# A change to a kernel

A Trainium2 kernel in raw Bass. Each change is traced through the code before it is run; then its result is given, and at the end why.

## The inputs

The reference program's inputs, by name, type and shape:

~~~text
x: float32 [8, 128, 128]
cond_1024: float32 [8, 128]
fside_Bx1x1024x16_0: float32 [8, 1, 128, 16]
L0_cond_router_W: float32 [256, 8]
L0_cond_router_bias: float32 [8]
L0_cond_w1: float32 [128, 256]
L0_cond_w3: float32 [128, 256]
L0_cond_w2: float32 [256, 128]
L0_cond_W1e: float32 [8, 128, 128]
L0_cond_W2e: float32 [8, 128, 128]
L0_ffn_router_w: float32 [8, 128]
L0_ffn_w1: float32 [128, 1536]
L0_ffn_w2: float32 [1536, 128]
L1_cond_W_z: float32 [128, 128]
L1_cond_U_z: float32 [128, 128]
L1_cond_C_z: float32 [128, 128]
L1_cond_b_z: float32 [128]
L1_cond_W_r: float32 [128, 128]
L1_cond_U_r: float32 [128, 128]
L1_cond_C_r: float32 [128, 128]
L1_cond_b_r: float32 [128]
L1_cond_W: float32 [128, 128]
L1_cond_U: float32 [128, 128]
L1_cond_C: float32 [128, 128]
L1_cond_b: float32 [128]
L1_ffn_W1: float32 [8, 128, 512]
L1_ffn_b1: float32 [8, 512]
L1_ffn_W2: float32 [8, 512, 128]
L1_ffn_b2: float32 [8, 128]
L1_ffn_gate_w: float32 [128, 8]
L1_ffn_gate_b: float32 [8]
L1_ffn_temperature: float32 []
L2_cond_W: float32 [128, 128]
L2_cond_fc_bias: float32 [128]
L2_ffn_gate_w: float32 [128, 8]
L2_ffn_gate_b: float32 [8]
L2_ffn_w1: float32 [8, 128, 512]
L2_ffn_b1: float32 [8, 512]
L2_ffn_w2: float32 [8, 512, 128]
L2_ffn_b2: float32 [8, 128]
L3_cond_Wx: float32 [128, 128]
L3_cond_Wh: float32 [128, 128]
L3_cond_b: float32 [128]
L3_ffn_P_w: float32 [64, 128]
L3_ffn_U1: float32 [12, 64]
L3_ffn_U2: float32 [12, 64]
L3_ffn_U3: float32 [12, 64]
L3_ffn_W1: float32 [12, 512, 128]
L3_ffn_W2: float32 [12, 128, 512]
L3_ffn_b2: float32 [12, 128]
~~~

## The kernel

This version passes the check below. Parts that the changes do not touch are left out, as marked.

~~~python
from contextlib import ExitStack
import concourse.bass as bass
from concourse import mybir
F32 = mybir.dt.float32
F32R = mybir.dt.float32r
ALU = mybir.AluOpType
ACT = mybir.ActivationFunctionType
AX = mybir.AxisListType
P = 128
B, T, D = 8, 128, 128
CT = 32
CHUNKS = T // CT
N = CT * B
TILES = N // P
E = 8
E3 = 12
NR3 = 3
F = 512
Q = F // P
R = 16
DA = 64
LU = E * Q // 2
# ... lines 23 to 30 left out
HOLD = 4
MID_SLOT = 7
REST_C = 4
GRU_SLOT = L0_UNITS.index(("F", 5, 0)) + 5
def layer_units(stream, k, first=0, last=LU):
    return [(stream, i, k) for i in range(first, last)]
UNITS = L0_UNITS[:-HOLD] + layer_units("A", 0) + L0_UNITS[-HOLD:]
# ... lines 38 to 41 left out
SLOTS = len(UNITS) + 2
AT = {u: n for n, u in enumerate(UNITS)}
A_START = AT["A", 0, 0]
C3 = AT["A", 0, CHUNKS - 1]
SIG_SLOT = [AT["C", 5, k] + 5 for k in range(CHUNKS)]
SIG_SLOT[2] = AT["C", 5, CHUNKS - 1] + 1
SIG_LATE = SIG_SLOT[1]
GELU_AGAIN = AT["F", 5, 1], A_START - 2
UP_HI_SLOTS = [8, 9] + [14 + e for e in range(E - 2)], [A_START + 4 + 2 * e for e in range(E)]
W1_SLOTS = [AT[stream, i, k] for k in (1, 2) for stream, i in zip("AAABBB", (7, 9, 11, 7, 9, 11))]
def unit(n):
    return UNITS[n] if 0 <= n < len(UNITS) else ("", 0, 0)
def fills_y(u):
    return u[0] in "CF" and u[:2] != ("C", 0) or u[0] in "AB" and u[1] % 2 == 1
DOWNS = [n for n, u in enumerate(UNITS) if fills_y(u)]
def gru_steps(n):
    if n >= A_START:
        return [n - A_START + CT] if n - A_START < (CHUNKS - 1) * CT else []
    return []
def beat(n, quarter):
    g = 4 * (n - GRU_SLOT) + quarter
    if not GRU_SLOT <= n < A_START or g // 3 >= CT or g % 3 == 2:
        return None, None
    return (g // 3, None) if g % 3 == 0 else (None, g // 3)
def rnn_steps(n):
    return [2 * (n - C3), 2 * (n - C3) + 1] if C3 <= n < C3 + CT else []
L3_ADDR, L3_SCORE, L3_DW, W2_SLOT = [C3 + CT // 2 + i for i in (0, 1, 9, 6)]
POOL_FIRST = [0, 1, 2, 4]
W2_LATE = 6
AHEAD = [C3 + CT - 4 + j for j in range(E3 // 2)]
def x_early(n):
    stream, i, k = unit(n)
    return [("logits0", k)] if (stream, i) == ("A", 0) else [("logits1", k)] if (stream, i) == ("B", 0) else []
def x_mid(n):
    names = [(name, unit(n - lag)[2]) for name, lag, place in (
        ("c", 4, ("C", 5)), ("f", 4, ("F", 5)), ("logits", 5, ("C", 5)), ("sum0", 3, ("A", LU - 1)),
        ("sum1", 3, ("B", LU - 1))) if unit(n - lag)[:2] == place]
    return names
def x_late(n):
    names = [("mid", m) for m in range(3) if n == MID_SLOT + m // 2]
    names += [("zp", unit(n - 3)[2])] if unit(n - 3)[:2] == ("A", LU - 1) else []
    names += [(name, 0) for name, slot in (("addr", L3_ADDR), ("score", L3_SCORE)) if slot == n]
    return names
X = []
# ... lines 86 to 88 left out
M_PRO, M_L3 = 2, 3
Y_L3 = 2 * E3 // 4
def m_of(*name):
    return M_PRO + X.index(name)
U0_L3 = len(UNITS)
Y0_L3 = len(DOWNS)
M0_L3 = M_PRO + len(X)
def routed(l, k):
    return 2 * k + l + 1 + ((l, k) == (1, CHUNKS - 1))
def at(start, n):
    return slice(start, start + n)
def made_by_act(n):
    return sum(stream in "FAB" or stream == "C" and i > 1 for stream, i, c in UNITS[:n + 1])
class OwnOrder:
    def __init__(self, engine, sem):
        self.engine, self.sem, self.n = engine, sem, 0
    def __call__(self, instruction):
        instruction.then_inc(self.sem, 1)
        self.n += 1
        self.engine.wait_ge(self.sem, self.n)
def adaln_ffn_program(nc, a, out):
    with ExitStack() as ctx:
        def sb(name, shape, dtype=F32, scope=ctx):
            return scope.enter_context(nc.sbuf_tensor(name, shape, dtype))
        def parts(name, shape):
            return sb(name + "_hi", shape, F32R), sb(name + "_lo", shape, F32R)
        def psum(name):
            return ctx.enter_context(nc.psum_tensor(name, [P, 512], F32))
        def sem(name):
            return ctx.enter_context(nc.semaphore(name))
# ... lines 119 to 144 left out
        h3 = sb("h3", [P, B + T * B])
        xT = h3[:, B:]
        x3 = sb("x3", [P, T * B])
# ... lines 148 to 155 left out
        acc_a = sb("acc_a", [P, TILES, D])
# ... lines 157 to 163 left out
        NG = TILES * NR3 * E3
# ... lines 165 to 214 left out
        l3_in, x3_c, addr = sb("l3_in", [P, N])[:, :], sb("x3_c", [P, N])[:, :], sb("addr", [DA, N])[:, :]
# ... lines 216 to 245 left out
        dw1 = nc.dram_tensor("dw1", (CHUNKS, E3, N), F32, kind="Internal").ap()
        U = [psum("U0"), psum("U1")]
        Y = [psum("Y0"), psum("Y1")]
        M = [psum("M0"), psum("M1")]
        ZR = psum("ZR")
        HH = psum("HH")
# ... lines 252 to 259 left out
        m_full, m_free = sem("m_full"), sem("m_free")
# ... lines 261 to 278 left out
        rnn_pre, rnn_h = sem("rnn_pre"), sem("rnn_h")
        l3_consts, l3_ready, out_done = sem("l3_consts"), sem("l3_ready"), sem("out_done")
# ... lines 281 to 323 left out
        FIRST, SMALL, LATE = len(first_loads), len(small_loads) + len(address_loads), len(late_loads)
        def low_of(j):
            return (scaled_all, POOL_FIRST.index(j) + 1) if j in POOL_FIRST else (scaled_odd, (j - 1) // 2)
        def bank_of(*name):
            return M[m_of(*name) % 2]
        block = ctx.enter_context(nc.Block())
        @block.sync
        def _(sp):
# ... lines 332 to 361 left out
            def spread_weights(c):
                sp.wait_ge(comb_ready, 2 * CHUNKS + c + (c > 0))
                for b in range(P // 32):
                    sp.dma_start(dw1[c, :, :].rearrange("e (i b t) -> e i b t", i=TILES, t=32)[:, :, b, :],
                                 turned[at(b * 32, E3), :, :]).then_inc(dw_stored, 16)
                sp.wait_ge(dw_stored, 16 * (P // 32) * (c + 1))
                if c:
                    sp.wait_ge(weighted_full, c * (E3 // 2))
                else:
                    sp.wait_ge(u_full, AT["B", 0, CHUNKS - 1] + 1)
                sp.dma_start(l3_bc[:, :, :].rearrange("p e n -> p (e n)"),
                             dw1[c, :, :].rearrange("e n -> (e n)").unsqueeze(0).to_broadcast([P, N * E3])).then_inc(dw_loaded, 16)
            spread_weights(0)
            for c in range(CHUNKS):
                if c < CHUNKS - 1:
                    spread_weights(c + 1)
                for i in range(TILES):
                    sp.wait_ge(y_free, Y0_L3 + c * Y_L3 + (i + 1) * E3 // 4)
                    for b in range(P // CT):
                        sp.dma_start(out[i * (P // CT) + b, c * CT:(c + 1) * CT, :],
                                     acc_a[b * CT:(b + 1) * CT, i, :]).then_inc(out_done, 16)
            sp.wait_ge(out_done, CHUNKS * B * 16)
        @block.gpsimd
        def _(pool):
# ... lines 386 to 435 left out
            def gru_keep_of(step):
                h = h_gru[:, at((step - 1) % (2 * CT) * B, B)]
                if step:
                    pool.wait_ge(gru_h, step)
                pool.wait_ge(gru_gates, 2 * step + 2)
                own(nc.gpsimd.tensor_scalar(zh[:, :], zr_s[:, 0, :], -0.5, 0.5, ALU.mult, ALU.add))
                nc.gpsimd.tensor_tensor(out=keep[:, :], in0=zh[:, :], in1=h, op=ALU.mult).then_inc(gru_keep, 1)
# ... lines 443 to 447 left out
            def scaled_low(c, j):
                pool.wait_ge(scaled_hi, c * (E3 // 2) + j + 1)
                if c == 0:
                    pool.wait_ge(y_full, DOWNS.index(AT["B", 2 * j + 1, CHUNKS - 1]) + 1)
                source = weighted if c else l3_weighted
                nc.gpsimd.tensor_tensor(out=scaled[1][:, 2 * j:2 * j + 2, :].rearrange("p e n -> p (e n)"),
                                        in0=source[:, j % 2, :],
                                        in1=scaled[0][:, 2 * j:2 * j + 2, :].rearrange("p e n -> p (e n)"),
                                        op=ALU.subtract).then_inc(scaled_all, 1)
            def hidden_low(c, half):
                pool.wait_ge(l3_hid_hi, 2 * c + half + 1)
                nc.gpsimd.tensor_tensor(out=hid3[1][:, half, :], in0=gated[:, half, :], in1=hid3[0][:, half, :],
                                        op=ALU.subtract).then_inc(l3_hid_all, 1)
# ... lines 461 to 470 left out
        def _(sc):
            sc.wait_ge(ident_made, 1)
            nc.scalar.activation(table[:, :], ident[:, 0:1], ACT.Tanh)
            def load_small(loads):
                for dst, src in loads:
                    sc.dma_start(dst, src).then_inc(ld_small, 16)
            sc.wait_ge(zeros, 1)
            load_small(small_loads[:9])
            def sigmoid_c():
                sc.wait_ge(m_free, M_PRO)
                nc.scalar.activation(sig_a[:, 0:T * B // P * E], score[:, 0:T * B // P * E], ACT.Sigmoid).then_inc(l0_sig, 1)
            def mid_copies(n):
                if n == MID_SLOT + 1:
                    m = bank_of("mid", 0)
                    sc.wait_ge(m_full, m_of("mid", 0) + 1)
                    nc.scalar.activation(l2_uT[:, :], m[:, 0:P], ACT.Copy)
                    nc.scalar.activation(l2_wT[:, :], m[:, P:2 * P], ACT.Copy).then_inc(m_free, 1)
                if n == MID_SLOT + 2:
                    m = bank_of("mid", 2)
                    sc.wait_ge(m_full, m_of("mid", 2) + 1)
                    sc.wait_ge(m_free, m_of("mid", 1) + 1)
                    nc.scalar.activation(b1T[:, :], m[:, 0:2 * E * Q], ACT.Copy)
                    nc.scalar.activation(l3_pT[:, :], m[:, 128:128 + DA], ACT.Copy)
                    nc.scalar.activation(l3_uT[:, :], m[0:DA, 256:256 + NR3 * E3], ACT.Copy).then_inc(m_free, 1)
            def gru_gates_of(step):
                sc.wait_ge(gru_zr, 2 * step + 1)
                nc.scalar.activation(zr_s[:, 1, :], HH[:, at(step % CT * B, B)], ACT.Tanh, scale=0.5).then_inc(gru_gates, 1)
                sc.wait_ge(gru_zr, 2 * step + 2)
                nc.scalar.activation(zr_s[:, 0, :], ZR[:, at(step % CT * B, B)], ACT.Tanh, scale=0.5).then_inc(gru_gates, 1)
            def gru_cand_of(step):
                sc.wait_ge(gru_hh, step + 1)
                nc.scalar.activation(cand[:, :], HH[:, at(N + step % CT * B, B)], ACT.Tanh).then_inc(gru_cand, 1)
            def rnn_step(step):
                sc.wait_ge(rnn_pre, step + 1)
                nc.scalar.activation(h3[:, at((step + 1) * B, B)], ZR[:, at(step % CT * B, B)], ACT.Tanh,
                                     bias=rnn_b[:, 0:1]).then_inc(rnn_h, 1)
            def hidden(n):
                stream, i, k = unit(n)
                if (stream, i) == ("C", 1) or not stream:
                    return
                sc.wait_ge(u_full, n + 1)
                if (stream, i) == ("C", 0):
                    nc.scalar.activation(act[:, :], U[n % 2][:, :], ACT.Tanh, scale=0.5).then_inc(e_full, 1)
# ... lines 514 to 523 left out
            def square_l0(n):
                stream, i, k = unit(n)
                if stream == "F":
                    sc.wait_ge(relu_done, k * 6 + i + 1)
                    nc.scalar.activation(gated[:, n % 4, :], relu[:, i % 2, :], ACT.Square).then_inc(ga_full, 1)
            def sigmoid_l0(n):
                if n in SIG_SLOT:
                    sc.wait_ge(m_free, m_of("logits", SIG_SLOT.index(n)) + 1)
                    nc.scalar.activation(sig_a[:, 0:TILES * E], score[:, 0:TILES * E], ACT.Sigmoid).then_inc(l0_sig, 1)
            def table_of(func):
                nc.scalar.activation(table[:, :], ident[:, 0:1], func)
            def softmax_tanh(count, n, r=R12):
                sc.wait_ge(soft_gap, count)
                nc.scalar.activation(r[1][:, 0:n], r[5][:, 0:n], ACT.Tanh, scale=0.5).then_inc(soft_tanh, 1)
            def routing(n):
                for l, stream in enumerate("AB"):
                    if unit(n - 1)[:2] == (stream, 0):
                        softmax_tanh(routed(l, unit(n - 1)[2]), TILES * E)
                if n == L3_SCORE + 2:
                    softmax_tanh(2 * CHUNKS, TILES * NR3 * E3, R3)
            def l2_input(n):
                if unit(n - 4)[:2] == ("A", LU - 1):
                    k = unit(n - 4)[2]
                    sc.wait_ge(pre_full, k + 1)
                    nc.scalar.activation(l2_in[:, :], bank_of("zp", k)[:, 0:N], ACT.Gelu).then_inc(l2_gelu, 1)
            def up_high(n):
                for l in range(2):
                    if n not in UP_HI_SLOTS[l]:
                        continue
                    e = UP_HI_SLOTS[l].index(n)
                    if e == 0:
                        sc.wait_ge((ld_l1, ld_l2)[l], 16 * L12_LOADS)
                        if l == 1:
                            sc.wait_ge(y_full, DOWNS.index(AT["C", 5, CHUNKS - 1]) + 1)
                    nc.scalar.activation(up[l][0][:, e, :], (l1_up_raw, l2_up_raw)[l][:, e, :], ACT.Copy).then_inc(up_hi, 1)
            def scaled_first_high(j):
                sc.wait_ge(weighted_full, j + 1)
                sc.wait_ge(u_full, AT["B", 2 * j + 1, CHUNKS - 1] + 1)
                nc.scalar.activation(scaled[0][:, 2 * j:2 * j + 2, :].rearrange("p e n -> p (e n)"), l3_weighted[:, j % 2, :],
                                     ACT.Copy).then_inc(scaled_hi, 1)
            def l3_high(n):
                if n - 1 in AHEAD:
                    scaled_first_high(AHEAD.index(n - 1))
                if n in W1_SLOTS:
                    e = W1_SLOTS.index(n)
                    sc.wait_ge(w1_turned, e + 1)
                    nc.scalar.activation(l3_up[0][:, e, :], l3_up_turned[:, e, :], ACT.Copy).then_inc(w1_hi, 1)
                if 0 <= n - W2_SLOT < E3:
                    e = n - W2_SLOT
                    sc.wait_ge(w2_turned, e + 1)
                    nc.scalar.activation(l3_dn[0][:, e, :, :], l3_dn_turned[:, e, :, :], ACT.Copy).then_inc(w2_hi, 1)
            for n in range(A_START):
                for quarter in range(4):
# ... lines 577 to 592 left out
                        mid_copies(n)
                    if quarter == 2 and n != SIG_LATE:
                        hidden(n)
                    if quarter == 3 and n == 0:
                        load_small(small_loads[9:])
                    if quarter == 3 and n == 1:
                        sigmoid_c()
                    if quarter == 3 and n not in (SIG_LATE, SIG_SLOT[2]):
                        sigmoid_l0(n)
                    if quarter == 3 and n != SIG_LATE:
                        square_l0(n)
                    if quarter == 3:
                        up_high(n)
            for n in range(A_START, SLOTS):
                steps, rnn = gru_steps(n), rnn_steps(n)
                for step in steps:
                    gru_gates_of(step)
                    gru_cand_of(step)
                for step in rnn[:1]:
                    rnn_step(step)
                l2_input(n)
                hidden(n)
                l3_high(n - 1)
                for step in rnn[1:]:
                    rnn_step(step)
                sigmoid_l0(n)
                routing(n)
                square_l0(n)
                up_high(n)
            for n in range(SLOTS, AHEAD[-1] + 3):
                if n - 2 in AHEAD:
                    scaled_first_high(AHEAD.index(n - 2))
            def idle(*_):
                pass
            def scaled_high(c, j):
                sc.wait_ge(weighted_full, c * (E3 // 2) + j + 1)
                nc.scalar.activation(scaled[0][:, 2 * j:2 * j + 2, :].rearrange("p e n -> p (e n)"), weighted[:, j % 2, :],
                                     ACT.Copy).then_inc(scaled_hi, 1)
            def l3(c, step, route_next):
                for half in range(2):
                    for s in range(8):
                        step(half * 8 + s)
                    if half == 0 and route_next:
                        softmax_tanh(2 * CHUNKS + c + 2, TILES * NR3 * E3, R3)
                    sc.wait_ge(u_full, U0_L3 + c * 2 + half + 1)
                    sc.wait_ge(y_full, Y0_L3 + c * Y_L3)
                    nc.scalar.activation(gated[:, half, :], U[half][:, :], ACT.Gelu).then_inc(l3_hid, 1)
                    sc.wait_ge(l3_hid, 2 * c + half + 1)
                    nc.scalar.activation(hid3[0][:, half, :], gated[:, half, :], ACT.Copy).then_inc(l3_hid_hi, 1)
                n = 0
                for j in range(E3 // 2 + 1):
                    for q in range(4 if j < E3 // 2 else 0):
                        n += 1
                        if n % 3 != 0:
                            step(16 + n - n // 3 - 1)
                    if route_next and j:
                        scaled_high(c + 1, j - 1)
            for c in range(2):
                l3(c, lambda s, c=c: rnn_step((c + 2) * CT + s), True)
            l3(2, idle, True)
            l3(CHUNKS - 1, idle, False)
        @block.vector
        def _(dve):
            own = OwnOrder(dve, dve_own)
            v = nc.vector
            def tt(out, in0, in1, op):
                return v.tensor_tensor(out=out, in0=in0, in1=in1, op=op)
            def ts(out, in0, s1, op0, s2=None, op1=None):
                if op1 is None:
                    return v.tensor_scalar(out, in0, s1, None, op0)
                return v.tensor_scalar(out, in0, s1, s2, op0, op1)
            def stt(out, in0, scalar, in1, op0, op1):
                return v.scalar_tensor_tensor(out=out, in0=in0, scalar=scalar, in1=in1, op0=op0, op1=op1)
            def grp(t, g, n):
                return t[:, 0:g * n].rearrange("p (g n) -> p g n", g=g)
            def over(t, g, n):
                return t[:, 0:g].unsqueeze(2).to_broadcast([P, g, n])
            def by_tile(bank):
                return bank[:, 0:TILES * D].rearrange("p (i d) -> p i d", i=TILES)
            def rank_compare(scores, g, n, room, parts=range(3)):
                s = grp(scores, g, n)
                ca, cb = [t[:, 0:g * n * n].rearrange("p (g a b) -> p g a b", g=g, a=n) for t in room]
                other = s.unsqueeze(2).to_broadcast([P, g, n, n])
                mine = s.unsqueeze(3).to_broadcast([P, g, n, n])
                earlier = earlier8 if n == E else earlier12
                if 0 in parts:
                    own(tt(ca, other, mine, ALU.is_gt))
                if 1 in parts:
                    own(tt(cb, other, mine, ALU.is_equal))
                if 2 in parts:
                    own(tt(cb, cb, earlier[:, :, :].unsqueeze(1).to_broadcast([P, g, n, n]), ALU.mult))
            def rank_mask_top(g, n, k, room, r=R12, parts=range(2)):
                score, sig_a, sig_b, rank, mask, gap, top, den = r
                ca, cb = [t[:, 0:g * n * n].rearrange("p (g a b) -> p g a b", g=g, a=n) for t in room]
                if 0 in parts:
                    own(tt(ca, ca, cb, ALU.add))
                if 1 in parts:
                    own(v.tensor_reduce(out=grp(rank, g, n), in_=ca, axis=AX.X, op=ALU.add))
                    own(ts(mask[:, 0:g * n], rank[:, 0:g * n], k - 0.5, ALU.is_lt))
            def top_mask(scores, g, n, k, room):
                rank_compare(scores, g, n, room)
                rank_mask_top(g, n, k, room)
            def softmax_gaps(g, n, r=R12):
                score, sig_a, sig_b, rank, mask, gap, top, den = r
                own(v.tensor_reduce(out=top[:, 0:g], in_=grp(score, g, n), axis=AX.X, op=ALU.max))
                tt(grp(gap, g, n), grp(score, g, n), over(top, g, n), ALU.subtract).then_inc(soft_gap, 1)
            def softmax_terms(count, g, n, r=R12):
                m = g * n
                score, sig_a, sig_b, rank, mask, gap, top, den = r
                dve.wait_ge(soft_tanh, count)
                own(ts(sig_b[:, 0:m], sig_a[:, 0:m], -1.0, ALU.mult, 1.0, ALU.add))
                own(v.reciprocal(sig_b[:, 0:m], sig_b[:, 0:m]))
                own(stt(sig_a[:, 0:m], sig_a[:, 0:m], 1.0, sig_b[:, 0:m], ALU.add, ALU.mult))
# ... lines 706 to 718 left out
            def h_of(step):
                return h_gru[:, at(step % (2 * CT) * B, B)]
            def gru_reset(step):
                h = h_of(step - 1)
                dve.wait_ge(gru_gates, 2 * step + 1)
                if step:
                    dve.wait_ge(gru_h, step)
                stt(rh[:, :], zr_s[:, 1, :], 1.0, h, ALU.add, ALU.mult).then_inc(gru_rh, 1)
            def gru_update(step):
                dve.wait_ge(gru_cand, step + 1)
                dve.wait_ge(gru_keep, step + 1)
                own(stt(fresh[:, :], zr_s[:, 0, :], 1.0, cand[:, :], ALU.add, ALU.mult))
                stt(h_of(step), fresh[:, :], 0.5, keep[:, :], ALU.mult, ALU.add).then_inc(gru_h, 1)
            def split_l1(step):
                if step % CT not in (CT // 2 + 4, CT - 1):
                    return
                half = step % CT == CT - 1
                if half:
                    dve.wait_ge(gru_h, step + 1)
                src = h_gru[:, at(step // CT % 2 * N + half * (N // 2), N // 2)]
                cols = at(half * (N // 2), N // 2)
                own(v.tensor_copy(l1_x[0][:, cols], src))
                tt(l1_x[1][:, cols], src, l1_x[0][:, cols], ALU.subtract).then_inc(l1_split, 1)
            def x_part(i, steps):
                return v.tensor_copy(xT.rearrange("d (t b) -> d b t", b=B)[:, at(4 * i, 4), steps],
                                     Y[i][:, :].rearrange("d (b t) -> d b t", b=4)[:, :, steps])
# ... lines 745 to 747 left out
            for i in range(2):
                x_part(i, at(CT, T - CT)).then_inc(x_rest, 1)
            dve.wait_ge(m_full, 1)
            own(v.tensor_copy(condT[:, :], M[0][:, 0:B]))
            v.tensor_copy(cond_tok[:, :].rearrange("d (t b) -> d t b", b=B),
# ... lines 753 to 755 left out
            own(v.reciprocal(inv_temp[:, :], bc[:, 3 * E:]))
            v.tensor_copy(h3[:, 0:B], condT[:, :]).then_inc(set_up, 1)
            dve.wait_ge(consts, 5)
            GX = T * B // P
            SX = GX * E
            def scores_c():
                dve.wait_ge(m_full, M_PRO)
                own(v.tensor_copy(okay[:, :], M[1][:, SX:SX + E]))
                tt(grp(score, GX, E), grp(M[1], GX, E), okay[:, :].unsqueeze(1).to_broadcast([P, GX, E]), ALU.add).then_inc(m_free, 1)
# ... lines 765 to 806 left out
            S = TILES * E
            def f_router_compare(k):
                dve.wait_ge(l0_sig, k + 1)
                rank_compare(sig_a, TILES, E, (cmp_a, cmp_b))
            def f_router_weights(k, parts=range(3)):
                comb_b = comb_f[k % 2]
                if 0 in parts:
                    own(tt(comb_b[:, :], sig_a[:, 0:S], mask[:, 0:S], ALU.mult))
                    own(v.tensor_reduce(out=den[:, 0:TILES], in_=grp(comb_b, TILES, E), axis=AX.X, op=ALU.add))
                if 1 in parts:
                    own(ts(den[:, 0:TILES], den[:, 0:TILES], 1e-20, ALU.add))
                    own(v.reciprocal(den[:, 0:TILES], den[:, 0:TILES]))
                if 2 in parts:
                    own(tt(grp(comb_b, TILES, E), grp(comb_b, TILES, E), over(den, TILES, E), ALU.mult))
            PAIR = [((i * 2 + e2) * D, e2, i) for e2 in range(2) for i in range(TILES)]
            def finish(n):
                stream, i, k = unit(n)
                if (stream, i) == ("C", 0):
                    dve.wait_ge(e_full, k + 1)
                    stt(silu[:, :], act[:, :], 1.0, U[n % 2][:, :], ALU.add, ALU.mult).then_inc(silu_done, 1)
                if (stream, i) == ("C", 1):
                    dve.wait_ge(u_full, n + 1)
                    dve.wait_ge(silu_done, k + 1)
                    stt(gated[:, n % 4, :], silu[:, :], 0.5, U[n % 2][:, :], ALU.mult, ALU.mult).then_inc(gd_full, 1)
            def add_l0(n, part):
# ... lines 832 to 835 left out
                if (stream, i) == ("C", 1):
                    if part == 0:
                        dve.wait_ge(y_full, j + 1)
                        v.tensor_copy(acc_a[:, :, :], by_tile(Y[j % 2])).then_inc(y_free, 1)
                        dve.wait_ge(y_free, j + 1)
                elif stream == "C":
# ... lines 842 to 847 left out
            def taken(*name):
                dve.wait_ge(m_full, m_of(*name) + 1)
                return bank_of(*name)
            def later_set_up():
                m = taken("mid", 1)
                dve.wait_ge(m_free, m_of("mid", 0) + 1)
                tt(pair_bias[:, 0:3 * D], pair_bias[:, 0:3 * D], m[0:40, 0:3 * D], ALU.add).then_inc(m_free, 1)
# ... lines 855 to 867 left out
            def up_low(n):
                if n - 1 in UP_HI_SLOTS[1]:
                    e = UP_HI_SLOTS[1].index(n - 1)
                    dve.wait_ge(up_hi, E + e + 1)
                    tt(l2_up_lo[:, e, :], l2_up_raw[:, e, :], l2_up_hi[:, e, :], ALU.subtract).then_inc(up_split[1], 1)
            def turn_w1(n):
                if n in W1_SLOTS:
                    e = W1_SLOTS.index(n)
                    if e == 0:
                        dve.wait_ge(ld_w1, 16 * W1_LOADS)
                    v.transpose(l3_up_turned[:, e, :].rearrange("p (q b f) -> p b q f", q=Q, f=32),
                                stage[:, at(e * F, F)].rearrange("p (b q f) -> p b q f", q=Q, f=32)).then_inc(w1_turned, 1)
                if n - 2 in W1_SLOTS:
                    e = W1_SLOTS.index(n - 2)
                    dve.wait_ge(w1_hi, e + 1)
                    tt(l3_up[1][:, e, :], l3_up_turned[:, e, :], l3_up[0][:, e, :], ALU.subtract).then_inc(w1_split, 1)
            def w2_low(e):
                dve.wait_ge(w2_hi, e + 1)
                tt(l3_dn[1][:, e, :, :], l3_dn_turned[:, e, :, :], l3_dn[0][:, e, :, :], ALU.subtract).then_inc(w2_split, 1)
            def turn_w2(n):
                e = n - W2_SLOT
                if 0 <= e < E3:
                    if e % 4 == 0:
                        dve.wait_ge(ld_w2[e // 4], 16 * W2_LOADS)
                    v.transpose(l3_dn_turned[:, e, :, :].rearrange("p q (j o) -> p j q o", o=32),
                                w2_raw[:, e, :, :, :]).then_inc(w2_turned, 1)
                if 0 <= e - 2 < W2_LATE:
                    w2_low(e - 2)
            def route_f(n, stages=(1, 2, 3)):
                for k, slot in enumerate(SIG_SLOT):
                    if n == slot + 1 and 1 in stages:
                        f_router_compare(k + 1)
                    if n == slot + 2 and 2 in stages:
                        rank_mask_top(TILES, E, 2, (cmp_a, cmp_b))
                    if n == slot + 3 and 3 in stages:
                        f_router_weights(k)
            def route_f_quarter(n, quarter):
                for k, slot in enumerate(SIG_SLOT):
                    place = 4 * (n - slot - 1) + quarter - 1
                    if place == 0:
                        dve.wait_ge(l0_sig, k + 2)
                    if place in (0, 1, 2):
                        rank_compare(sig_a, TILES, E, (cmp_a, cmp_b), (place,))
                    if place in (3, 4):
                        rank_mask_top(TILES, E, 2, (cmp_a, cmp_b), parts=(place - 3,))
                    if place in (5, 6, 7):
                        f_router_weights(k, (place - 5,))
            def add_layer(n):
                stream, i, k = unit(n)
                if stream and stream in "AB" and i % 2 == 1:
                    j, e = DOWNS.index(n), i // 2
                    acc, comb_l = ((acc_a, mix_l[0]), (acc_b, mix_l[1]))[stream == "B"]
                    if e == 0:
                        dve.wait_ge(comb_ready, routed(int(stream == "B"), k))
                    for part in range(TILES):
                        add_expert(j, [(t * D, t, t, e) for t in range(TILES)], part, acc, comb_l, e == 0)
            def routing_scores(l, k):
                bank = taken(f"logits{l}", k)
                tt(grp(score, TILES, E), grp(bank, TILES, E),
                   bc[:, (1 + l) * E:(2 + l) * E].unsqueeze(1).to_broadcast([P, TILES, E]), ALU.add).then_inc(m_free, 1)
                dve.wait_ge(m_free, m_of(f"logits{l}", k) + 1)
                if l == 0:
                    own(ts(score[:, 0:S], score[:, 0:S], inv_temp[:, 0:1], ALU.mult))
                softmax_gaps(TILES, E)
            def layer_sums(n):
# ... lines 933 to 938 left out
                if (stream, i) == ("B", LU - 1):
                    tt(x3[:, at(k * N, N)], x1[:, at(k * N, N)], taken("sum1", k)[:, 0:N], ALU.add).then_inc(m_free, 1)
                stream, i, k = unit(n - 4)
                if (stream, i) == ("A", LU - 1):
# ... lines 943 to 945 left out
            def turn_weights(weights, turned, on_groups):
                own(v.transpose(turned[:, :, :].rearrange("p i t -> p (i t)"), weights[:, :, :].rearrange("p i t -> p (i t)")))
                return tt(on_groups[:, :].rearrange("p (i b t) -> p i b t", i=TILES, t=32),
                          turned[:, :, :].unsqueeze(2).to_broadcast([P, TILES, P // 32, 32]),
                          group_mask[:, :].unsqueeze(1).unsqueeze(3).to_broadcast([P, TILES, P // 32, 32]), ALU.mult)
            def routing(n):
                for l, stream in enumerate("AB"):
                    for back in (0, 1, 2, 3, 4, 5):
# ... lines 954 to 966 left out
                        if back == 5:
                            turn_weights(mix_l[l], comb_turned, (combT_a, combT_b)[l]).then_inc(combT_ready, 1)
            def l3_gather(c):
                dve.wait_ge(rnn_h, (c + 1) * CT)
                v.tensor_copy(l3_in.rearrange("p (b t) -> p b t", b=B),
                              h3[:, at(c * N + B, N)].rearrange("p (t b) -> p b t", b=B)).then_inc(l3_ready, 1)
            def l3_residual(c):
                v.tensor_copy(x3_c.rearrange("p (b t) -> p b t", b=B),
                              x3[:, at(c * N, N)].rearrange("p (t b) -> p b t", b=B)).then_inc(l3_ready, 1)
            def l3_address(idx, bank):
                dve.wait_ge(m_full, idx + 1)
                v.tensor_copy(addr, bank[0:DA, 0:N]).then_inc(m_free, 1)
            GR = TILES * NR3
            def l3_scores(idx, bank):
                dve.wait_ge(m_full, idx + 1)
                v.tensor_copy(R3[0][:, :], bank[:, 0:GR * E3]).then_inc(m_free, 1)
                dve.wait_ge(m_free, idx + 1)
                softmax_gaps(GR, E3, R3)
            def l3_compare(parts=range(3)):
                rank_compare(R3[0], GR, E3, (l3_cmp_a, l3_cmp_b), parts)
            def l3_mask(parts=range(2)):
                rank_mask_top(GR, E3, 3, (l3_cmp_a, l3_cmp_b), R3, parts)
            def l3_weights(c):
                dve.wait_ge(comb_ready, 2 * CHUNKS + c + (c > 0))
                turn_weights(third, third_turned, dwT_third).then_inc(third_ready, 1)
            def taken_late(n):
                if n == L3_ADDR:
                    l3_address(m_of("addr", 0), bank_of("addr", 0))
                if n == L3_SCORE:
                    l3_scores(m_of("score", 0), bank_of("score", 0))
                if n == L3_DW:
                    l3_weights(0)
            def bc_of(j):
                return l3_bc[:, 2 * j:2 * j + 2, :]
            def l3_scale_first(j):
                if j == 0:
                    dve.wait_ge(dw_loaded, 16)
                if j >= 2:
                    dve.wait_ge(*low_of(j - 2))
                tt(l3_weighted[:, j % 2, :].rearrange("p (e n) -> p e n", e=2), bc_of(j),
                   l3_in.unsqueeze(1).to_broadcast([P, 2, N]), ALU.mult).then_inc(weighted_full, 1)
            def l3_low_first(j):
                dve.wait_ge(scaled_hi, j + 1)
                dve.wait_ge(y_full, DOWNS.index(AT["B", 2 * j + 1, CHUNKS - 1]) + 1)
                tt(scaled[1][:, 2 * j:2 * j + 2, :].rearrange("p e n -> p (e n)"), l3_weighted[:, j % 2, :],
                   scaled[0][:, 2 * j:2 * j + 2, :].rearrange("p e n -> p (e n)"), ALU.subtract).then_inc(scaled_odd, 1)
# ... lines 1013 to 1025 left out
            def l3_ahead(n):
                if n - 3 in AHEAD and AHEAD.index(n - 3) not in POOL_FIRST:
                    l3_low_first(AHEAD.index(n - 3))
                if n - 1 in AHEAD:
                    l3_scale_first(AHEAD.index(n - 1))
# ... lines 1031 to 1064 left out
                finish(n - 1)
                route_f(n)
                later = unit(n - 3)[:2] == ("F", 0)
                if not later:
                    add_l0(n - 3, 0)
                    add_l0(n - 3, 1)
                if unit(n - 3)[1] == LU - 1:
                    add_layer(n - 3)
                for step in steps:
                    gru_update(step)
                take_sums(n)
                for part in range(0 if later else 2, 4):
                    add_l0(n - 3, part)
                layer_sums(n)
                routing(n)
                l3_first(n)
                if unit(n - 3)[1] != LU - 1:
                    add_layer(n - 3)
                up_low(n)
                turn_w1(n)
                turn_w2(n)
                l3_ahead(n)
                for step in steps:
                    split_l1(step)
            def l3_scale(c, j):
                done = c * (E3 // 2) + j
                if j == 0:
                    dve.wait_ge(dw_loaded, 16 * (c + 1))
                dve.wait_ge(scaled_all, done - 1 - E3 // 2 + len(POOL_FIRST))
                tt(weighted[:, j % 2, :].rearrange("p (e n) -> p e n", e=2), bc_of(j),
                   l3_in.unsqueeze(1).to_broadcast([P, 2, N]), ALU.mult).then_inc(weighted_full, 1)
            add_layer(len(UNITS) - 1)
            layer_sums(len(UNITS) + 2)
            for n in range(SLOTS, AHEAD[-1] + 4):
                l3_ahead(n)
            def l3(c, route_next):
                m0, y0 = M0_L3 + c * M_L3, Y0_L3 + c * Y_L3
                own(v.tensor_copy(mix2[:, :, :], comb[:, :].rearrange("p (i r e) -> p i r e", i=TILES, r=NR3)[:, :, 1, :]))
                if route_next:
                    l3_gather(c + 1)
                    l3_address(m0, M[0])
                    l3_scores(m0 + 1, M[1])
                    l3_compare()
                    l3_mask()
                    softmax_terms(2 * CHUNKS + 2 + c, GR, E3, R3)
                    softmax_combine(GR, E3, comb, R3)
                for e in range(W2_LATE, E3 if c == 0 else 0):
                    w2_low(e)
                sums = m0 + 2 if route_next else m0
                dve.wait_ge(m_full, sums + 1)
                if c:
                    dve.wait_ge(out_done, c * (B * 16))
                v.tensor_copy(acc_a[:, :, :], by_tile(M[0])).then_inc(m_free, 1)
                dve.wait_ge(m_free, sums + 1)
                if route_next:
                    l3_residual(c + 1)
                    l3_weights(c + 1)
                for i in range(TILES):
                    for g in range(E3 // 4):
                        j = i * (E3 // 4) + g
                        dve.wait_ge(y_full, y0 + j + 1)
                        for e4 in range(4):
                            e = 4 * g + e4
                            ins = stt(acc_a[:, i, :], Y[j % 2][:, e4 * D:(e4 + 1) * D], mix2[:, i, e:e + 1], acc_a[:, i, :],
                                      ALU.mult, ALU.add)
                            if e4 < 3:
                                own(ins)
                            else:
                                ins.then_inc(y_free, 1)
                                dve.wait_ge(y_free, y0 + j + 1)
                        if route_next:
                            l3_scale(c + 1, j)
            for c in range(CHUNKS):
                l3(c, c < CHUNKS - 1)
        @block.tensor
        def _(pe):
            def mm(out, lhsT, rhs, start=True, stop=True, shared=False):
                return nc.tensor.matmul(out, lhsT, rhs, start=start, stop=stop, skip_group_check=shared)
            def mm3(out, lhsT, rhs, first, last):
                mm(out, lhsT[0], rhs[0], first, False)
                mm(out, lhsT[1], rhs[0], False, False)
                return mm(out, lhsT[0], rhs[1], False, last)
            def tiles(t):
                return [t[:, i * P:(i + 1) * P] for i in range(TILES)]
            def wait_m(idx):
                pe.wait_ge(m_free, idx - 1)
            def transpose_tiles(bank, acc):
                for i in range(TILES):
                    last = nc.tensor.transpose(bank[:, i * P:(i + 1) * P], acc[:, i, :], ident[:, :])
                last.then_inc(m_full, 1)
            def keep_busy(products):
                for _ in range(products):
                    mm(HH[:, 0:P], ident[:, :], ident[:, :])
            pe.wait_ge(ident_made, 1)
            keep_busy(8)
# ... lines 1160 to 1165 left out
            def router_c():
                pe.wait_ge(ld_first, 16 * FIRST)
                pe.wait_ge(consts, 5)
                mm(M[0][:, 0:B], cond[:, :], ident[0:B, 0:B])
                mm(M[0][:, B:B + 3 * E + 1], ones_row[:, 0:P], rows[:, :])
                mm(M[0][:, 64:64 + E], l0f_rw_in[:, :], ident[0:E, 0:E]).then_inc(m_full, 1)
                pe.wait_ge(set_up, 1)
                pe.wait_ge(x_rest, 2)
                for i in range(T * B // P):
                    mm(M[1][:, i * E:(i + 1) * E], xT[:, i * P:(i + 1) * P], l0_rw[:, 0, :])
                last = mm(M[1][:, T * B // P * E:(T * B // P + 1) * E], cond_tok[:, :], l0_rw[:, 1, :])
                last.then_inc(m_full, 1)
            def bank(*name):
                wait_m(m_of(*name))
                return bank_of(*name)
            def later_set_up():
                pe.wait_ge(ld_small, 16 * SMALL)
                m = bank("mid", 0)
                nc.tensor.transpose(m[:, 0:P], l2_v[:, :], ident[:, :])
                nc.tensor.transpose(m[:, P:2 * P], l2_w_in[:, :], ident[:, :]).then_inc(m_full, 1)
                m = bank("mid", 1)
                pe.wait_ge(set_up, 2)
                mm(m[0:40, 0:3 * D], cond_tok[:, 0:40], gru_c[:, :]).then_inc(m_full, 1)
            def address_set_up():
                m = bank("mid", 2)
                mm(m[:, 0:2 * E * Q], b1_in[:, :], ident[0:2 * E * Q, 0:2 * E * Q])
                mm(m[:, 128:128 + DA], l3_p_in[:, :], ident[0:DA, 0:DA])
                mm(m[0:DA, 256:256 + NR3 * E3], l3_u_in[:, :], ident[0:NR3 * E3, 0:NR3 * E3]).then_inc(m_full, 1)
            def gru_inputs(chunk):
                for g, bank in ((0, ZR[:, 0:N]), (1, HH[:, 0:N]), (2, HH[:, N:2 * N])):
                    mm(bank, pair_w[:, g * D:(g + 1) * D], sel_pair[:, :], g != 2, False, True)
                    mm(bank, gru_w[:, g, :], x1[:, at(chunk * N, N)], False, False, True)
# ... lines 1198 to 1210 left out
            def gru_cand_of(step):
                pe.wait_ge(gru_rh, step + 1)
                mm(HH[:, at(N + step % CT * B, B)], gru_u[:, 2, :], rh[:, :], False, False, True).then_inc(gru_hh, 1)
            def rnn_inputs(c):
                if c:
                    pe.wait_ge(rnn_h, c * CT)
                mm(ZR[:, 0:N], rnn_w[:, 0, :], x3[:, at(c * N, N)], True, False, True)
            def rnn_step(step):
                if step:
                    pe.wait_ge(rnn_h, step)
                mm(ZR[:, at(step % CT * B, B)], rnn_w[:, 1, :], h3[:, at(step * B, B)], False, False, True).then_inc(rnn_pre, 1)
            def wait_hidden(n):
                stream, i, k = unit(n)
                if (stream, i) == ("C", 0):
                    pe.wait_ge(silu_done, k + 1)
                elif (stream, i) == ("C", 1):
                    pe.wait_ge(gd_full, k + 1)
                else:
                    pe.wait_ge(ga_full, made_by_act(n))
# ... lines 1230 to 1309 left out
            def logits(n):
# ... lines 1311 to 1319 left out
                for t, xt in enumerate(tiles(x)):
                    last = mm(m[:, t * E:(t + 1) * E], xt, gate_w[:, int(stream == "B"), :])
                last.then_inc(m_full, 1)
            def sums_l0(n):
                stream, i, k = unit(n - 4)
# ... lines 1325 to 1329 left out
                    transpose_tiles(bank("f", k), acc_b)
                stream, i, k = unit(n - 5)
                if (stream, i) == ("C", 5):
                    pe.wait_ge(m_free, m_of("c", k) + 1)
                    m = bank("logits", k)
                    for t, x in enumerate(tiles(c0[k % 2])):
                        last = mm(m[:, t * E:(t + 1) * E], x, l0f_rw[:, :])
                    last.then_inc(m_full, 1)
            def layer_sum(n):
                stream, i, k = unit(n - 3)
                if not stream or stream not in "AB" or i != LU - 1:
                    return
                l = int(stream == "B")
                m = bank(f"sum{l}", k)
                pe.wait_ge(combT_ready, 2 * k + l + 1)
                if (l, k) == (0, 0):
                    pe.wait_ge(ld_bias, 16 * len(bias_loads))
                mm(m[:, 0:N], b2[l][:, :], (combT_a, combT_b)[l][:, :], True, False, True)
                pe.wait_ge(y_free, DOWNS.index(n - 3) + 1)
                for t in range(TILES):
                    last = mm(m[:, t * P:(t + 1) * P], (acc_a, acc_b)[l][:, t, :], ident[:, :], False, True, True)
                last.then_inc(m_full, 1)
            def l2_pre(n):
                if unit(n - 4)[:2] == ("A", LU - 1):
                    k = unit(n - 4)[2]
                    pe.wait_ge(z_scaled, k + 1)
                    mm(bank_of("zp", k)[:, 0:N], l2_uT[:, :], z1m[:, :], False, True, True).then_inc(pre_full, 1)
            def l2_inner(n):
                if unit(n - 3)[:2] == ("A", LU - 1):
                    k = unit(n - 3)[2]
                    m, x = bank("zp", k), x1[:, at(k * N, N)]
                    mm(m[:, 0:N], pair_w[:, 3 * D:], sel_pair[:, :], True, False, True)
                    pe.wait_ge(m_free, m_of("sum0", k) + 1)
                    mm(m[:, 0:N], l2_wT[:, :], x, False, False, True)
                    mm(m[:, N:], l2_v[:, :], x, False, True, True).then_inc(m_full, 1)
            def idle(*_):
                pass
            def l3_address(c, idx, bank):
                pe.wait_ge(l3_ready, 2 * c + 1)
                wait_m(idx)
                mm(bank[0:DA, 0:N], l3_pT[:, :], l3_in).then_inc(m_full, 1)
            def l3_scores(addr_idx, idx, bank):
                wait_m(idx)
                pe.wait_ge(m_free, addr_idx + 1)
                for i in range(TILES):
                    last = mm(bank[:, i * NR3 * E3:(i + 1) * NR3 * E3], addr[:, i * P:(i + 1) * P], l3_uT[:, :])
                last.then_inc(m_full, 1)
            def l3_first(n):
                if n == L3_ADDR:
                    l3_address(0, m_of("addr", 0), bank_of("addr", 0))
                if n == L3_SCORE:
                    l3_scores(m_of("addr", 0), m_of("score", 0), bank_of("score", 0))
            for n in range(A_START):
                for quarter in range(4):
                    gates, cand_step = beat(n, quarter)
                    if gates is not None:
                        gru_gates_of(gates)
                    if cand_step is not None:
                        gru_cand_of(cand_step)
                    if quarter < 2:
                        project(n, (quarter,))
                    else:
                        if quarter == 2:
                            sums_l0(n)
                        down(n - 2, (quarter - 2,))
                if n == 1:
                    router_c()
                if n == MID_SLOT:
                    later_set_up()
                if n == MID_SLOT + 1:
                    address_set_up()
            for n in range(A_START, SLOTS):
                rnn = rnn_steps(n)
                for step in gru_steps(n):
                    gru_gates_of(step)
                logits(n)
                project(n)
                for step in gru_steps(n):
                    gru_cand_of(step)
# ... lines 1409 to 1420 left out
            layer_sum(len(UNITS) + 2)
            def l3(c, step, route_next):
                m0, y0 = M0_L3 + c * M_L3, Y0_L3 + c * Y_L3
                n = 0
                for half in range(2):
                    for h in range(2):
                        for e in range(E3):
                            if half == h == 0 and e % 2 == 0:
                                if c:
                                    pe.wait_ge(scaled_all, (c - 1) * (E3 // 2) + len(POOL_FIRST) + e // 2 + 1)
                                else:
                                    pe.wait_ge(*low_of(e // 2))
                            q = 2 * half + h
                            last = mm3(U[half][:, h * N:(h + 1) * N], [w[:, e, q * P:(q + 1) * P] for w in l3_up],
                                       [x[:, e, :] for x in scaled], e == 0, e == E3 - 1)
                            if h == 1 and e == E3 - 1:
                                last.then_inc(u_full, 1)
                            n += 1
                            if n % 3 == 0:
                                step(n // 3 - 1)
                            if n == 8 and route_next:
                                l3_address(c + 1, m0, M[0])
                            if n == 14 and route_next:
                                l3_scores(m0, m0 + 1, M[1])
                pe.wait_ge(l3_ready, 2 * c + 2)
                wait_m(m0 + 2 if route_next else m0)
                pe.wait_ge(third_ready, c + 1)
                for i in range(TILES):
                    mm(M[0][:, i * D:(i + 1) * D], dwT_third[:, i * P:(i + 1) * P], l3_b2[:, :], True, False)
                    last = mm(M[0][:, i * D:(i + 1) * D], x3_c[:, i * P:(i + 1) * P], ident[:, :], False, True)
                last.then_inc(m_full, 1)
                n = 0
                for i in range(TILES):
                    for g in range(E3 // 4):
                        j = i * (E3 // 4) + g
                        pe.wait_ge(y_free, y0 + j - 1)
                        if c == i == 0:
                            pe.wait_ge(w2_split, 4 * (g + 1))
                        for q in range(2 * Q):
                            hid, w = (hid3[0], (0, 1)) if q < Q else (hid3[1], (0,))
                            if j == 0 and q % 2 == 0:
                                pe.wait_ge(l3_hid_hi if q < Q else l3_hid_all, 2 * c + q % Q // 2 + 1)
                            b = q % Q
                            hid = hid[:, b // 2, (b % 2) * N + i * P:(b % 2) * N + (i + 1) * P]
                            for side in w:
                                last = mm(Y[j % 2][:, :].rearrange("p (e d) -> p e d", e=4), hid, l3_dn[side][:, 4 * g:4 * g + 4, b, :], q == side == 0, q == 2 * Q - 1)
                            if q == 2 * Q - 1:
                                last.then_inc(y_full, 1)
                            if q % 2 == 1:
                                n += 1
                                if n % 3 != 0:
                                    step(16 + n - n // 3 - 1)
# ... lines 1473 to 1478 left out
_INS = ["x", "cond_1024", "fside_Bx1x1024x16_0", "L0_cond_router_W", "L0_cond_router_bias", "L0_cond_w1", "L0_cond_w3",
# ... lines 1480 to 1485 left out
def kernel(**inputs):
# ... lines 1487 to 1491 left out
    for name in _INS:
        arr = np.atleast_1d(np.ascontiguousarray(inputs[name]))
        arrays[name + "_dram"] = arr
        aps[name] = nc.dram_tensor(name + "_dram", arr.shape, F32, kind="ExternalInput").ap()
    out = nc.dram_tensor("out_dram", (B, T, D), F32, kind="ExternalOutput").ap()
# ... lines 1497 to 1500 left out
~~~

## The check

Each version is built for the chip and then run in the instruction-level simulator with its race detector on. The run must end, and the outputs must be finite and agree with the reference within bounds. A version can fail by a data race, a semaphore race, a deadlock, NaN or inf, wrong values, a read of memory that it has not written, or a refusal by the build. The simulator fills memory that was never written with NaN and refuses most reads of bytes that still belong to an earlier tile.

## Change 1, to the kernel above

~~~diff
--- before.py
+++ after.py
@@ -629,9 +629,19 @@
                 nc.scalar.activation(scaled[0][:, 2 * j:2 * j + 2, :].rearrange("p e n -> p (e n)"), weighted[:, j % 2, :],
                                      ACT.Copy).then_inc(scaled_hi, 1)
             def l3(c, step, route_next):
+                m0 = M0_L3 + c * M_L3
+                sums = m0 + 2 if route_next else m0
+                if route_next:
+                    sc.wait_ge(rnn_h, (c + 2) * CT)
+                    nc.scalar.activation(l3_in.rearrange("p (b t) -> p b t", b=B),
+                                         h3[:, at((c + 1) * N + B, N)].rearrange("p (t b) -> p b t", b=B),
+                                         ACT.Copy).then_inc(l3_ready, 1)
                 for half in range(2):
                     for s in range(8):
                         step(half * 8 + s)
+                        if route_next and (half, s) == (0, 2):
+                            sc.wait_ge(m_full, m0 + 1)
+                            nc.scalar.activation(addr, M[0][0:DA, 0:N], ACT.Copy).then_inc(m_free, 1)
                     if half == 0 and route_next:
                         softmax_tanh(2 * CHUNKS + c + 2, TILES * NR3 * E3, R3)
                     sc.wait_ge(u_full, U0_L3 + c * 2 + half + 1)
@@ -639,6 +649,17 @@
                     nc.scalar.activation(gated[:, half, :], U[half][:, :], ACT.Gelu).then_inc(l3_hid, 1)
                     sc.wait_ge(l3_hid, 2 * c + half + 1)
                     nc.scalar.activation(hid3[0][:, half, :], gated[:, half, :], ACT.Copy).then_inc(l3_hid_hi, 1)
+                sc.wait_ge(m_full, sums + 1)
+                if route_next:
+                    sc.wait_ge(m_free, m0 + 2)
+                if c:
+                    sc.wait_ge(out_done, c * (B * 16))
+                nc.scalar.activation(acc_a[:, :, :], M[0][:, 0:TILES * D].rearrange("p (i d) -> p i d", i=TILES),
+                                     ACT.Copy).then_inc(m_free, 1)
+                if route_next:
+                    nc.scalar.activation(x3_c.rearrange("p (b t) -> p b t", b=B),
+                                         x3[:, at((c + 1) * N, N)].rearrange("p (t b) -> p b t", b=B),
+                                         ACT.Copy).then_inc(l3_ready, 1)
                 n = 0
                 for j in range(E3 // 2 + 1):
                     for q in range(4 if j < E3 // 2 else 0):
@@ -1101,8 +1122,6 @@
                 m0, y0 = M0_L3 + c * M_L3, Y0_L3 + c * Y_L3
                 own(v.tensor_copy(mix2[:, :, :], comb[:, :].rearrange("p (i r e) -> p i r e", i=TILES, r=NR3)[:, :, 1, :]))
                 if route_next:
-                    l3_gather(c + 1)
-                    l3_address(m0, M[0])
                     l3_scores(m0 + 1, M[1])
                     l3_compare()
                     l3_mask()
@@ -1111,13 +1130,8 @@
                 for e in range(W2_LATE, E3 if c == 0 else 0):
                     w2_low(e)
                 sums = m0 + 2 if route_next else m0
-                dve.wait_ge(m_full, sums + 1)
-                if c:
-                    dve.wait_ge(out_done, c * (B * 16))
-                v.tensor_copy(acc_a[:, :, :], by_tile(M[0])).then_inc(m_free, 1)
                 dve.wait_ge(m_free, sums + 1)
                 if route_next:
-                    l3_residual(c + 1)
                     l3_weights(c + 1)
                 for i in range(TILES):
                     for g in range(E3 // 4):
~~~

### Trace

**1. Hunks in order.**
- Hunk 1 (ACT `l3`): adds the gather of h3 into `l3_in` (waits `rnn_h`, increments `l3_ready`) and, after step s=2 of half 0, a copy of M[0] to `addr` (waits `m_full`, increments `m_free`).
- Hunk 2 (ACT `l3`): adds, after both halves, M[0] to `acc_a` (waits `m_full`, `m_free`, `out_done`; increments `m_free`) and x3 to `x3_c` (increments `l3_ready`).
- Hunk 3 (DVE `l3`): drops the calls `l3_gather(c + 1)` and `l3_address(m0, M[0])`, with their waits on `rnn_h` and `m_full` m0+1.
- Hunk 4 (DVE `l3`): drops the `acc_a` copy, its waits on `m_full` and `out_done`, and `l3_residual`; it keeps `dve.wait_ge(m_free, sums + 1)`.

**2. Operand legality.** All four are ScalarE copies in fp32. Two read PSUM (64x256 and 128x2x128 within one bank) and two read SBUF. The Trainium skill's PSUM page lets ScalarE read PSUM, and its ScalarE page lists copy as filler in every table set. `l3_in`, `x3_c` and `addr` are already APs, so `.rearrange` and bare `addr` work. `M0_L3`, `M_L3`, `M` and `acc_a` are in scope. M[0] columns 0:256 match `TILES * D` = 2*128. Legal.

**3. Gather: is h3 complete?** c=0 waits `rnn_h` ≥ 64. `rnn_steps` yields steps 0..63 over C3..C3+31. c=1 waits 96: `l3(0)` runs `rnn_step((c+2)*CT+s)` with s=0..15 in the halves, and 16..31 from n=1..24 without multiples of 3. c=2 waits 128, reached by `l3(1)` in the same way. Each count was reached by earlier instructions of the same queue, so the wait cannot block on ACT itself. Columns read for c=0 are 264..519; the next write, step 64, goes to column 520. No overlap.

**4. Gather: can it overwrite `l3_in` while DVE still reads chunk c?** The readers are `l3_scale_first(j)` (c=0) and `l3_scale(c, j)`. Before `l3(0)`, ACT runs `scaled_first_high(5)`, whose `sc.wait_ge(weighted_full, j + 1)` means 6: all six multiplies are done. Before `l3(1)`, `scaled_high(1, 5)` waits `weighted_full` ≥ 12; before `l3(2)`, 18. PE's read in `l3_address` for chunk c is behind the `m_full` that DVE's scores waited on before those multiplies. Closed on both sides.

**5. Gather: does DVE still see the new `l3_in`?** `l3_scale(c+1, 0)` used to follow the gather on its own queue. Now DVE passes `l3_scores`, waiting `m_full` m0+2; PE sent that after `pe.wait_ge(m_free, addr_idx + 1)`; ACT's address copy sends that, behind the gather in ACT's queue, which the PSUM page calls strict FIFO. PE additionally waited `l3_ready` for its address matmul, which uses `l3_in`. The read is ordered through that chain.

**6. `l3_ready` counts.** Chunk 0's two increments are DVE's (their call site is in left-out lines of `l3_first`); PE needs 2 in `l3(0)`. Could ACT's third arrive before DVE's second? `l3_first(n)` runs only inside the slot loop, while `l3_scale_first(5)`, the multiply ACT waited for, is issued at AHEAD[5]+1. With C3+32 = `len(UNITS)`, as A and B have 16 units each in chunk 3, that is `SLOTS`, in the tail loop. So DVE's two precede. Then ACT alone gives gather 3, residual 4, gather 5, residual 6, 7, 8. PE asks 3, 2, 5, 4, 7, 6, 8 in its program order; each value has one author order.

**7. `m_free` now has two authors in `l3`. Is each value ordered?** c=0: the last earlier increment is `sum1` in DVE's `layer_sums(len(UNITS) + 2)`. PE's `wait_m(m0)` demands only m0-1, so that wait alone would let ACT's address increment overtake it. But ACT passed `weighted_full` ≥ 6, whose last increment is issued after `layer_sums(len(UNITS) + 2)`. Then address (ACT) gives m0+1; DVE's scores follow through PE's wait on m0+1, giving m0+2; ACT waits `m_free` m0+2 before the sums copy, giving m0+3. The next address is ACT's own. For c=3, sums = m0 = M0_L3+9, and ACT itself made the previous value. No value can be met by a different increment.

**8. M[0] reuse between chunks.** For chunk c+1's address, `wait_m(m0)` gives m0-1, one short of the previous sums copy from the same bank M[0]. Can PE overwrite M[0] while ACT reads it? PE also waits `l3_ready` 2(c+1)+1, made by the gather at the start of `l3(c)`, queued after the sums copy of `l3(c-1)`. For c=3, `wait_m(m0)` is likewise short, but `pe.wait_ge(l3_ready, 2 * c + 2)` = 8 is the residual issued after c=2's sums copy. Within a chunk, sums wait `m_free` m0+1, the address copy. At c=0 the gather follows DVE's last bank read by step 7. DVE meanwhile reads M[1] only, so there is no bank conflict.

**9. Deadlock at s=2?** PE: step 0 at n=3, step 1 at n=6, address at n=8, step 2 at n=9, step 3 at n=12, scores at n=14. ACT: gather, steps 0, 1, 2, address copy, step 3. PE's address needs only the gather and older counts. ACT's step 2 needs PE n=9, after the address. PE's step 3 waits `rnn_h` from ACT's step 2, before the copy, and scores at n=14 wait for the copy, which needs nothing later. `softmax_tanh` after s=7 needs DVE's scores, hence n=14, which precedes step 4 at n=15. For c=2, `idle` removes the steps and the order still holds. No cycle.

**10. Deadlock at the sums copy?** ACT waits `m_full` sums+1 after both hidden halves. PE before it needs `l3_ready` 2c+2 and `third_ready` c+1, both from the previous chunk's pass (or DVE's slots at c=0), and steps 0..15, already served. For c=1, `out_done` ≥ 128 needs SP's eight DMAs of chunk 0. SP issues them after `spread_weights(1)` and `y_free` for chunk 0, products of `l3(0)`; ACT has finished everything there. c=3 waits 384 for chunk 2 by the same path. ACT's later `scaled_high` and steps 16..31 are needed only by work after the sums. It drains.

**11. `acc_a` and `x3_c` hazards.** The ACT copy for c≥1 is after the output DMAs (`out_done`), themselves after DVE's `y_free`. At c=0 the last PE read of `acc_a` for the A sums precedes the m_full waited on. DVE's first accumulation is behind `dve.wait_ge(m_free, sums + 1)`, the copy's own increment, which also carries the removed `out_done` and `m_full` orders. `x3_c` is rewritten after PE's sums matmuls, because `m_full` sums+1 fires on their last. x3 chunks 1..3 were written by DVE `layer_sums` before `weighted_full` 6. `addr` is overwritten only after PE's later address matmul, which follows the old scores reads in PE order; matmuls complete in program order.

**12. Waits lost on DVE.** `rnn_h` and `m_full` m0+1 are implied by m0+2. `l3_weights(c + 1)` overwrites `dwT_third` behind `m_free` sums+1, hence after PE read it. `softmax_combine` is partly left out, but its inputs still follow `l3_scores`.

**13. Weighing.** No fault was found. The riskiest new access is ACT's write of `l3_in` while DVE could be multiplying with the old chunk; `sc.wait_ge(weighted_full, c * (E3 // 2) + j + 1)` at j=5, and its first-chunk twin, close it. The remaining doubt lies in left-out lines. The version is expected to pass.

Verdict before the run: it passes the check (chance of passing: 90 in 100).

### Result

The version failed with a data race.

~~~text
PsumBankConflict: PSUM bank conflict (core 0): PE WRITE(M0) and the earlier DVE READ(M0) both use PSUM bank 4, partitions 0-31, and nothing orders them: the earlier instruction is DVE instruction #1021 and engine PE is only synchronized with DVE instructions through #1020.
Prior Instruction I-5043 : DVE TensorTensor wait:S[m_full]>=39 out=[dt.float32@x3_set+768:[[1024, 128], [1, 256]]] in=[dt.float32@x1_set+768:[[1024, 128], [1, 256]], dt.float32@M0_set:[[512, 128], [1, 256]]] op=AluOpType.add  update:S[m_free]++1
Current Instruction I-8470 :  PE Matmult wait:S[m_free]>=38 out=[dt.float32@M0_set:[[512, 64], [1, 256]]] in=[dt.float32@l3_in_set:[[256, 128], [1, 256]], dt.float32@l3_pT_set:[[64, 128], [1, 64]]] start_tensor_calc=True stop_tensor_calc=True tile_size=(128, 64) tile_position=(0, 0)  update:S[m_full]++1
~~~

## Trying a fix

PE's first write of M0 for the chunk 1 address meets DVE #1021, the read for `sum1` of chunk 3. DVE's wait `m_full`>=39 gives that read index 38; its increment makes `m_free` 39. PE's `wait_m(m0)`, with m0 = 39, asks only 38: safe for alternating banks, but indices 38 and 39 both use M[0]. Removing DVE's `l3_gather(c + 1)`, queued behind that read, removed the order which `l3_ready` supplied. ACT's gather has only `weighted_full` 6 behind it; since PE knows DVE only through #1020, that multiply likely precedes the read, the slot count resting on left-out lines. A repair can make PE's address matmul wait for `m_free` m0. In PE's `l3` this covers each chunk and also puts ACT's next `m_free` increment behind DVE's.

~~~diff
--- before.py
+++ after.py
@@ -1454,4 +1454,5 @@
                                 step(n // 3 - 1)
                             if n == 8 and route_next:
+                                pe.wait_ge(m_free, m0)
                                 l3_address(c + 1, m0, M[0])
                             if n == 14 and route_next:
~~~

For c=0 the new wait counts the increment of DVE's `sum1` read, so the address matmul follows it; for c=1 and c=2 it counts ACT's previous sums copy of M[0]. DVE's `sum1` needs only work PE issued before `l3(0)`, so no cycle is expected. The author order of `m_free` 39 and 40 is closed too. The remaining risk is another order that rested on `weighted_full` 6, such as the early `l3_ready` counts. Chance of passing: 83 in 100.

The patched version passed the check.

The run confirms the added wait, though the patched version was not run on a chip. It cures the fault: PE's first address matmul now follows the last `sum1` read. For c=1 and c=2 the wait repeats an order that `l3_ready` already carries, so nothing of the change is given up. The cause left the place of multiply 6 to left-out lines; printed counts settle it, as shown below.

## Why change 1 failed

The code decides it: `wait_m(idx)` does not wait for the release of the previous index, which by itself is sound only while consecutive indices alternate banks. Before the change the gather stood behind the `sum1` read in DVE's queue, and PE's wait for the gather's `l3_ready` increment protected the bank. The Trainium skill's PSUM page says hardware does not arbitrate a TensorE write against a VectorE read of one bank and quadrant; an overlap would raise `PSUM_COLLISION`, mostly with wrong data read. Whether the timing ever overlaps was not run.

The trace in hindsight. Step 8 asked the right question and closed it "by step 7". Its sentence that DVE "reads M[1] only" is false at c=0, where DVE still reads M[0] for `sum1`. Steps 6 and 7 rest on "With C3+32 = `len(UNITS)`", which was assumed.

Printed code contradicts it. `routed(1, CHUNKS - 1)` is 9, while L3's first softmax uses count `2 * CHUNKS` = 8 at `L3_SCORE + 2` = C3+19. ACT's `routing` takes the A/B streams first, at slot unit+1, so B's last chunk must start at C3+19 or later. Then `len(UNITS)` is at least C3+35 and `SLOTS` at least C3+37.

`l3_scale_first(5)` runs at `AHEAD[5]` + 1 = C3+34, inside the slot loop and before `layer_sums(len(UNITS) + 2)`. So `weighted_full` 6 proves nothing about `sum1`.

Step 7's single order of `m_free` values fails with it: ACT's address increment could also have met a count meant for `sum1`. The patched version's wait closes that as well. Step 6's proof of the `l3_ready` order falls too, and step 11's claim fails for x3 chunk 3. Neither is shown to be a fault.

To carry over. When a signalling instruction moves to another engine, list what its old queue position ordered, and check that some order still left, a wait on the bank's own semaphore or another, puts the next writer of the bank behind its last reader. Derive slot positions from the printed counts before using them as an order.
